# A change to a kernel

A Trainium2 kernel in raw Bass. Each change is traced through the code before it is run; then its result is given, and at the end why.

## The inputs

From the reference program:

~~~python
kernel_name = 'mk_sandwich_d1_jaxref_r8_41a33e'
_drawn_inputs = setup_inputs
def setup_inputs(seed: int=0):
    np.random.seed(seed)
    _w = jnp.asarray
    def _L0_attn_setup():
        import jax, jax.numpy as jnp
        import numpy as np
        DIM = 128
        def _circ_conv(x, key):
            D = x.shape[-1]
            return jnp.fft.irfft(jnp.fft.rfft(x, axis=-1) * jnp.fft.rfft(key), n=D, axis=-1)
        def _circ_corr(x, key):
            D = x.shape[-1]
            return jnp.fft.irfft(jnp.fft.rfft(x, axis=-1) * jnp.conj(jnp.fft.rfft(key)), n=D, axis=-1)
        key = jax.random.key(seed)
        k0, k1, k2 = jax.random.split(key, 3)
        B, T, D = (4, 256, DIM)
        x = jax.random.normal(k0, (B, T, D), dtype=jnp.float32)
        bind_key = jax.random.normal(k1, (D,), dtype=jnp.float32) * 0.02
        unbind_key = jax.random.normal(k2, (D,), dtype=jnp.float32) * 0.02
        gate = jnp.ones((1,), dtype=jnp.float32)
        decay = jnp.asarray(0.9, dtype=jnp.float32)
        return {'x': x, 'bind_key': bind_key, 'unbind_key': unbind_key, 'gate': gate, 'decay': decay}
    _L0_attn_in = _L0_attn_setup()
    def _L0_ffn_setup():
        import jax, jax.numpy as jnp
        import numpy as np
        S, B, H, F, E, K = (256, 4, 128, 512, 8, 2)
        key = jax.random.key(seed)
        k1, k2, k3, k4 = jax.random.split(key, 4)
        scale_h = 1.0 / np.sqrt(H)
        scale_f = 1.0 / np.sqrt(F)
        return {'x': jax.random.normal(k1, (S, B, H), dtype=jnp.float32), 'router_w': jax.random.normal(k2, (H, E), dtype=jnp.float32) * scale_h, 'w1': jax.random.normal(k3, (E, H, F), dtype=jnp.float32) * scale_h, 'w2': jax.random.normal(k4, (E, F, H), dtype=jnp.float32) * scale_f}
    _L0_ffn_in = _L0_ffn_setup()
    _d = {'L0_attn_x': _L0_attn_in['x'], 'L0_attn_bind_key': _L0_attn_in['bind_key'], 'L0_attn_unbind_key': _L0_attn_in['unbind_key'], 'L0_attn_gate': _L0_attn_in['gate'], 'L0_attn_decay': _L0_attn_in['decay'], 'L0_ffn_router_w': _L0_ffn_in['router_w'], 'L0_ffn_w1': _L0_ffn_in['w1'], 'L0_ffn_w2': _L0_ffn_in['w2']}
    _x0 = _d['L0_attn_x']
    _d['L0_attn_x'] = jax.random.normal(jax.random.fold_in(jax.random.key(seed), 1), (4, 512, 128), dtype=_x0.dtype)
    del _x0
    return _d
def setup_inputs(seed=0):
    import zlib
    import numpy as np
    out = dict(_drawn_inputs(seed))
    spreads = {}
    factors = {}
    for name, (base, spread) in spreads.items():
        noise = np.random.default_rng([zlib.crc32(name.encode()), seed]).standard_normal(out[name].shape)
        drawn = base * np.exp(spread * noise) if base else spread * noise
        out[name] = jnp.asarray(drawn.astype(out[name].dtype))
    for name, factor in factors.items():
        out[name] = (out[name] * factor).astype(out[name].dtype)
    return out
~~~

## The kernel

This version passes the check below. Parts that the changes do not touch are left out, as marked.

~~~python
from contextlib import ExitStack
import concourse.bass as bass
from concourse import mybir
P = 128
D = 128
SEQS, SEQ = 4, 512
TOKENS = SEQS * SEQ
TILES = TOKENS // P
CHUNKS = SEQ // P
E, F, K = 8, 512, 2
FC = F // P
EPS = 1e-5
WARMING = 20
LOWEST = -3e38
REGION = TOKENS + P
FULL_BLOCKS = K * TOKENS // P
BLOCKS = (K * TOKENS + E * (P - 1)) // P
SPARE = BLOCKS - FULL_BLOCKS
ROW = D + 2
ADDR, GATE = D, D + 1
RING = 8
ROUNDS = BLOCKS // RING
REST = BLOCKS - ROUNDS * RING
F32 = mybir.dt.float32
I32 = mybir.dt.int32
BF16 = mybir.dt.bfloat16
ALU = mybir.AluOpType
ACT = mybir.ActivationFunctionType
AX = mybir.AxisListType
def build(nc, x_in, keys_in, scalars_in, router_in, w1_in, w2_in, out, slots, returned):
    ctx = ExitStack()
    with ctx:
        def sb(name, shape, dt=F32):
            return ctx.enter_context(nc.sbuf_tensor(name, shape, dt))
        def sem(name):
            return ctx.enter_context(nc.semaphore(name))
        x = sb("x", [P, TILES, D])
        n1 = sb("n1", [P, TILES, D])
        mixed = sb("mixed", [P, TILES, D])
        normed = sb("normed", [P, TILES, D])
        x1 = sb("x1", [P, TILES, D])
        n3 = sb("n3", [P, TILES, D])
        holo_t = sb("holo_t", [P, SEQS, SEQ])
        n3_t = sb("n3_t", [P, SEQS, SEQ])
        rows = sb("rows", [P, TILES, K, ROW])
        slot_of = sb("slot_of", [P, TILES, K], I32)
        w1 = sb("w1", [P, E, F])
        w2 = sb("w2", [P, E, FC, D])
        router = sb("router", [P, E])
        ident = sb("ident", [P, P])
        below = sb("below", [P, P], BF16)
        ones = sb("ones", [P, P], BF16)
        minus_half = sb("minus_half", [P, CHUNKS])
        prefer = sb("prefer", [P, CHUNKS, E])
        region_row = sb("region_row", [P, E])
        step_no = sb("step_no", [P, BLOCKS])
        pads = sb("pads", [P, E + SPARE, ROW])
        scalars = sb("scalars", [P, 2])
        hankel = sb("hankel", [P, 2, P])
        mix = sb("mix", [P, P])
        dpow = sb("dpow", [P, 9])
        dtmp = sb("dtmp", [P, 2])
        toep = [sb(f"toep{i}", [P, 3 * P]) for i in range(2)]
        decay_m = sb("decay_m", [P, SEQ])
        st = [sb(f"st{n}", [P, TILES, 6]) for n in range(4)]
        mv = [sb(f"mv{n}", [P, TILES, 2]) for n in range(4)]
        ve = [sb(f"ve{n}", [P, TILES]) for n in range(4)]
        rstd = [sb(f"rstd{n}", [P, TILES]) for n in range(4)]
        neg_mean = [sb(f"neg_mean{n}", [P, TILES]) for n in range(4)]
        shift = [sb(f"shift{n}", [P, TILES]) for n in range(4)]
        lg = sb("lg", [P, CHUNKS, E])
        lmax = sb("lmax", [P, CHUNKS])
# ... lines 73 to 81 left out
        pick = sb("pick", [P, CHUNKS, K, E])
        picks = sb("picks", [P, SEQS, CHUNKS, E], BF16)
        count = sb("count", [P, E])
        base = sb("base", [P, E])
        place = sb("place", [P, CHUNKS, E])
        chosen = sb("chosen", [P, CHUNKS, K, E])
        slotf = sb("slotf", [P, CHUNKS, K])
        pad_row = sb("pad_row", [P, E], I32)
        cnt_i = sb("cnt_i", [P, E], I32)
        nblk_i = sb("nblk_i", [P, E], I32)
        nblk = sb("nblk", [P, E])
        cum = [sb(f"cum{i}", [P, 4 + E]) for i in range(2)]
        past = sb("past", [P, BLOCKS, E])
        pastn = sb("pastn", [P, BLOCKS, E])
        be = sb("be", [P, BLOCKS])
        bn = sb("bn", [P, BLOCKS])
        bt = sb("bt", [P, BLOCKS])
        block_expert = sb("block_expert", [P, BLOCKS], I32)
        block_row = sb("block_row", [P, BLOCKS], I32)
        xg = [sb(f"xg{i}", [P, ROW]) for i in range(RING)]
        xg_t = [sb(f"xg_t{i}", [P, P]) for i in range(2)]
        w1_now = [sb(f"w1_now{i}", [P, F]) for i in range(2)]
        hid_t = [sb(f"hid_t{i}", [P, FC, P]) for i in range(2)]
        y = [sb(f"y{i}", [P, D]) for i in range(RING)]
        warm = sb("warm", [P, 1])
        yk = sb("yk", [P, TILES, K * D])
        bank = [ctx.enter_context(nc.psum_tensor(f"bank{i}", [P, 512], F32)) for i in range(8)]
        holo_ps, ret_ps, n3t_ps = bank[0:2], bank[2:4], bank[4:6]
# ... lines 110 to 118 left out
        w1_loaded = sem("w1_loaded")
# ... lines 120 to 125 left out
        table_consts = sem("table_consts")
# ... lines 127 to 151 left out
        logits_mm = sem("logits_mm")
        logits_out = sem("logits_out")
        ldif_done = sem("ldif_done")
        exp_done = sem("exp_done")
        picks_done = sem("picks_done")
        rank_mm = sem("rank_mm")
        router_step = sem("router_step")
        slots_done = sem("slots_done")
        gates_done = sem("gates_done")
        dispatched = sem("dispatched")
        pads_ready = sem("pads_ready")
        spare_padded = sem("spare_padded")
        padded = sem("padded")
        pad_rows_done = sem("pad_rows_done")
        table_step = sem("table_step")
        table_done = sem("table_done")
        xg_loaded = [sem(f"xg_loaded{i}") for i in range(RING)]
        xgt_mm = sem("xgt_mm")
        xgt_out = sem("xgt_out")
        w1_ready = sem("w1_ready")
        up_mm = sem("up_mm")
        gelu_done = sem("gelu_done")
        down_mm = sem("down_mm")
        y_done = sem("y_done")
        sends = sem("sends")
        y_sent = [sem(f"y_sent{i}") for i in range(RING)]
        yk_loaded = [sem(f"yk_loaded{i}") for i in range(SEQS)]
        ff_done = sem("ff_done")
        fn_done = sem("fn_done")
# ... lines 181 to 186 left out
        def of_seq(s):
            return slice(CHUNKS * s, CHUNKS * (s + 1))
        def tiles_of(s):
            return range(CHUNKS * s, CHUNKS * (s + 1))
        PAIR = 2
        def wait_normed(engine, first, done, s):
            if s == 0:
                engine.wait_ge(first, CHUNKS)
            else:
                engine.wait_ge(done, CHUNKS * s)
        @block.sync
        def _(sp):
            sp.dma_start(scalars[:], scalars_in).then_inc(scalars_loaded, 16)
            for s in range(SEQS):
                sp.dma_start(x[:, of_seq(s), :], x_tiles[s]).then_inc(x_loaded[s], 16)
            sp.dma_start(router[:], router_in).then_inc(router_loaded, 16)
            sp.wait_ge(pads_ready, 2)
            sp.dma_start(slots[E * REGION:E * REGION + SPARE * P, :].rearrange("(b p) c -> p b c", p=P),
                         pads[:, E:, :]).then_inc(spare_padded, 16)
            sp.wait_ge(pad_rows_done, 1)
            for e in range(E):
                first = sp.value_load(pad_row[0:1, e:e + 1], min_val=0, max_val=E * REGION - P)
                sp.dma_start(slots[bass.ds(first, P), :], pads[:, e, :]).then_inc(padded, 16)
            sp.wait_ge(table_done, 2)
            sp.wait_ge(spare_padded, 16)
            sp.wait_ge(padded, 16 * E)
            sp.wait_ge(dispatched, 16 * TILES * K)
            def load_block(r, j):
                i = j if r is None else r * RING + j
                row = sp.value_load(block_row[0:1, bass.ds(i, 1)], min_val=0,
                                    max_val=E * REGION + (SPARE - 1) * P)
                if r is not None:
                    sp.wait_ge(y_sent[j], r * 16)
                sp.dma_start(xg[j][:], slots[bass.ds(row, P), :]).then_inc(xg_loaded[j], 16)
            for j in range(RING):
                load_block(None, j)
            with sp.Fori(1, ROUNDS) as r:
                for j in range(RING):
                    load_block(r, j)
            for j in range(REST):
                load_block(ROUNDS, j)
            for j in range(RING):
                sp.wait_ge(y_sent[j], 16 * (ROUNDS + (j < REST)))
            back = returned[0:K * TOKENS, :].rearrange("(s c p k) d -> s p c (k d)", c=CHUNKS, p=P, k=K)
            for s in range(SEQS):
                sp.dma_start(yk[:, of_seq(s), :], back[s]).then_inc(yk_loaded[s], 16)
            for s in range(SEQS):
                sp.wait_ge(fo_done, s + 1)
                sp.dma_start(out_tiles[s], normed[:, of_seq(s), :]).then_inc(stored, 16)
            sp.wait_ge(stored, 16 * SEQS)
        @block.gpsimd
        def _(pool):
            pool.memset(toep[0][:], 0.0).then_inc(zeroed, 1)
            pool.wait_ge(zeroed, 1)
            pool.affine_select(out=toep[0][:, P:], in_=toep[0][:, P:], compare_op=ALU.not_equal, fill=1.0, base=0,
                               pattern=[[-1, 2 * P]], channel_multiplier=1).then_inc(toep_start, 1)
            pool.memset(toep[1][:, 0:P], 0.0).then_inc(toep_start, 1)
            pool.wait_ge(sig, 3)
            for b in range(8):
                if b:
                    pool.wait_ge(dpow_done, b)
                pool.tensor_tensor(out=dpow[:, b + 1:b + 2], in0=dpow[:, b:b + 1], in1=dpow[:, b:b + 1],
                                   op=ALU.mult).then_inc(dpow_done, 1)
            pool.memset(minus_half[:], -0.5).then_inc(half_done, 1)
            pool.memset(ident[:], 0.0).then_inc(ident_done, 1)
            pool.wait_ge(ident_done, 1)
            pool.affine_select(out=ident[:], in_=ident[:], compare_op=ALU.not_equal, fill=1.0, base=0,
                               pattern=[[-1, P]], channel_multiplier=1).then_inc(ident_done, 1)
            pool.wait_ge(half_done, 1)
            shifts = [0] * 4
            def one_over_std(s, n, with_shift):
                t = of_seq(s)
                shifts[n] += with_shift
                pool.wait_ge(aggr_done[n], CHUNKS * (s + 1))
                pool.tensor_scalar(ve[n][:, t], mv[n][:, t, 1], EPS, 1.0, ALU.add, ALU.mult).then_inc(eps_added[n], 1)
                if with_shift:
                    pool.tensor_scalar(neg_mean[n][:, t], mv[n][:, t, 0], -1.0, 0.0, ALU.mult, ALU.add) \
                        .then_inc(eps_added[n], 1)
                pool.wait_ge(eps_added[n], s + 1 + shifts[n])
                pool.tensor_tensor(out=rstd[n][:, t], in0=ve[n][:, t], in1=minus_half[:], op=ALU.pow) \
                    .then_inc(rstd_done[n], 1)
                if with_shift:
                    pool.wait_ge(rstd_done[n], s + 1)
                    pool.tensor_tensor(out=shift[n][:, t], in0=neg_mean[n][:, t], in1=rstd[n][:, t], op=ALU.mult) \
                        .then_inc(shift_done[n], 1)
            def dispatch(s, lots):
                pool.wait_ge(slots_done, s + 1)
                pool.wait_ge(gates_done, K * (s + 1))
                pool.wait_ge(rows_copied, K * (s + 1))
                for c, k in lots:
                    t = CHUNKS * s + c
                    pool.indirect_dma_start(
                        out=slots, out_offset=bass.IndirectOffsetOnAxis(ap=slot_of[:, t, k:k + 1], axis=0),
                        in_=rows[:, t, k, :], in_offset=None).then_inc(dispatched, 16)
            lots = [(c, k) for c in range(CHUNKS) for k in range(K)]
            one_over_std(0, 0, False)
            for s in range(1, SEQS):
                one_over_std(s, 0, True)
            pool.memset(below[:], 1.0).then_inc(router_consts, 1)
            pool.memset(ones[:], 1.0).then_inc(router_consts, 1)
            pool.wait_ge(router_consts, 2)
            pool.affine_select(out=below[:], in_=below[:], compare_op=ALU.is_gt, fill=0.0, base=0,
                               pattern=[[1, P]], channel_multiplier=-1).then_inc(router_consts, 1)
            pool.iota(prefer[:], pattern=[[0, CHUNKS], [-1, E]], base=E, channel_multiplier=0,
                      allow_small_or_imprecise_dtypes=True).then_inc(router_consts, 1)
            pool.iota(region_row[:], pattern=[[REGION, E]], base=0, channel_multiplier=0,
                      allow_small_or_imprecise_dtypes=True).then_inc(router_consts, 1)
            pool.memset(count[:], 0.0).then_inc(router_consts, 1)
            pool.iota(rows[:, :, :, ADDR].bitcast(I32), pattern=[[K * P, TILES], [1, K]], base=0,
                      channel_multiplier=K).then_inc(router_consts, 1)
            pool.memset(pads[:], 0.0).then_inc(pads_ready, 1)
            one_over_std(0, 1, False)
            pool.wait_ge(pads_ready, 1)
            pool.iota(pads[:, :, ADDR].bitcast(I32), pattern=[[P, E + SPARE]], base=K * TOKENS,
                      channel_multiplier=1).then_inc(pads_ready, 1)
            pool.iota(step_no[:], pattern=[[1, BLOCKS]], base=0, channel_multiplier=0,
                      allow_small_or_imprecise_dtypes=True).then_inc(table_consts, 1)
            for c in range(2):
                pool.memset(cum[c][:], 0.0).then_inc(table_consts, 1)
            one_over_std(0, 2, False)
            one_over_std(1, 1, False)
            one_over_std(2, 1, False)
            one_over_std(1, 2, True)
            one_over_std(3, 1, False)
            one_over_std(2, 2, True)
            pool.wait_ge(router_consts, 7)
            dispatch(0, lots)
            one_over_std(3, 2, True)
            for s in range(1, SEQS):
                dispatch(s, lots)
            def send(i, j):
                pool.wait_ge(y_done, i + 1 + PAIR)
                pool.sem_inc(sends, 1)
                pool.indirect_dma_start(
                    out=returned,
                    out_offset=bass.IndirectOffsetOnAxis(ap=xg[j][:, ADDR:ADDR + 1].bitcast(I32), axis=0),
                    in_=y[j][:], in_offset=None).then_inc(y_sent[j], 16)
            with pool.Fori(0, ROUNDS) as r:
                for j in range(RING):
# ... lines 326 to 331 left out
        def _(act):
# ... lines 333 to 338 left out
            act.activation(mix[:], mix_ps, ACT.Copy, scale=scalars[:, 0:1]).then_inc(mix_done, 1)
            def normalise(s, n, dst, src, done):
                act.wait_ge(shift_done[n], s + 1 if n == 3 else s)
                for t in tiles_of(s):
                    act.activation(dst[:, t, :], src[:, t, :], ACT.Identity, bias=shift[n][:, t:t + 1],
                                   scale=rstd[n][:, t:t + 1]).then_inc(done, 1)
            def holo_copy(s):
                act.wait_ge(holo_mm, s + 1)
                act.activation(holo_t[:, s, :], holo_ps[s % 2][:], ACT.Copy).then_inc(holo_out, 1)
            def n3t_copy(s):
                act.wait_ge(n3t_mm, s + 1)
                act.activation(n3_t[:, s, :], n3t_ps[s % 2][:], ACT.Copy).then_inc(n3t_out, 1)
            def rows_copy(s):
                wait_normed(act, n3_first, n3_done, s)
                for k in range(K):
                    act.activation(rows[:, of_seq(s), k, 0:D], n3[:, of_seq(s), :], ACT.Copy).then_inc(rows_copied, 1)
            def exps(s):
                act.wait_ge(ldif_done, 2 * (s + 1))
                act.activation(ex[:], ldif[:], ACT.Exp).then_inc(exp_done, 1)
# ... lines 358 to 368 left out
            holo_copy(3)
            act.dma_start(w1[:], w1_in.rearrange("e d f -> d e f")).then_inc(w1_loaded, 16)
            act.dma_start(w2[:], w2_in.rearrange("e (c f) d -> f e c d", f=P)).then_inc(w2_loaded, 16)
            for s in range(SEQS):
# ... lines 373 to 380 left out
            def rows_out(i, k):
                act.wait_ge(xgt_mm, i + 1)
                act.wait_ge(up_mm, i + 1)
                act.activation(xg_t[k % 2][:], xgt_ps[k % 2][:, 0:P], ACT.Copy).then_inc(xgt_out, 1)
            def gelu(i, k):
                act.wait_ge(up_mm, i + 1 + PAIR)
                act.wait_ge(down_mm, i + 1)
                act.activation(hid_t[k % 2][:].rearrange("p c t -> p (c t)"), up_ps[k % 2][:],
                               ACT.Gelu_apprx_tanh).then_inc(gelu_done, 1)
# ... lines 390 to 392 left out
            with act.Fori(0, ROUNDS) as r:
                for j in range(RING):
                    gelu(r * RING + (j + 1), j + 1)
                    rows_out(r * RING + (j + 2), j)
            for j in range(REST):
                if j + 1 < REST:
                    gelu(ROUNDS * RING + j + 1, j + 1)
                if j + 2 < REST:
                    rows_out(ROUNDS * RING + j + 2, j)
            for s in range(2):
                normalise(s, 3, mixed, n1, fn_done)
        @block.tensor
        def _(pe):
            pe.wait_ge(keys_loaded, 32)
            pe.matmul(mix_ps, hankel[:, 0, :], hankel[:, 1, :], start=True, stop=True).then_inc(mix_mm, 1)
            for _ in range(WARMING):
                pe.matmul(bank[5][:, 0:P], hankel[:, 0, :], hankel[:, 1, :], start=True, stop=True)
            pe.wait_ge(decay_m_done, CHUNKS - 1)
            def hologram(s):
                wait_normed(pe, n1_first, n1_done, s)
                if s >= 2:
                    pe.wait_ge(holo_out, s - 1)
                for c in range(CHUNKS):
                    mm = pe.matmul(holo_ps[s % 2][:, P * c:SEQ], n1[:, CHUNKS * s + c, :],
                                   decay_m[:, 0:SEQ - P * c], start=c == 0, stop=c == CHUNKS - 1)
                mm.then_inc(holo_mm, 1)
            def retrieve(s):
                pe.wait_ge(holo_out, s + 1)
                if s >= 2:
                    pe.wait_ge(mixed_done, s - 1)
                for c in range(CHUNKS):
                    mm = pe.matmul(ret_ps[s % 2][:, P * c:P * (c + 1)], holo_t[:, s, P * c:P * (c + 1)], mix[:],
                                   start=True, stop=True)
                mm.then_inc(ret_mm, 1)
            def logits(s):
                wait_normed(pe, n3_first, n3_done, s)
                for c in range(CHUNKS):
                    mm = pe.transpose(n3t_ps[s % 2][:, P * c:P * (c + 1)], n3[:, CHUNKS * s + c, :], ident[:])
                mm.then_inc(n3t_mm, 1)
                pe.wait_ge(n3t_out, s + 1)
                if s:
                    pe.wait_ge(logits_out, s)
                for c in range(CHUNKS):
                    mm = pe.matmul(logit_ps[:, c, :], n3_t[:, s, P * c:P * (c + 1)], router[:],
                                   start=True, stop=True)
                mm.then_inc(logits_mm, 1)
            def ranks(s):
                pe.wait_ge(picks_done, s + 1)
                pe.matmul(rank_ps, below[:], picks[:, s, :, :], start=True, stop=False)
                for c in range(CHUNKS - 1):
                    pe.matmul(rank_ps[:, c + 1:, :], ones[:],
                              picks[:, s, c:c + 1, :].broadcast_to([P, CHUNKS - 1 - c, E]),
                              start=False, stop=c == CHUNKS - 2)
                for c in range(CHUNKS):
                    mm = pe.matmul(total_ps, ones[:], picks[:, s, c, :], start=c == 0, stop=c == CHUNKS - 1)
                mm.then_inc(rank_mm, 1)
# ... lines 449 to 465 left out
            def turn_rows(i, r, j, k):
                pe.wait_ge(xg_loaded[j], r * 16 + 16)
                pe.wait_ge(xgt_out, i + 1)
                pe.transpose(xgt_ps[k % 2][:, 0:P], xg[j][:, 0:D], ident[:]).then_inc(xgt_mm, 1)
            def up(i, k):
                pe.wait_ge(w1_ready, i + 1 + PAIR)
                pe.wait_ge(xgt_out, i + 1 + PAIR)
                pe.wait_ge(gelu_done, i + 1)
                for c in range(FC):
                    mm = pe.matmul(up_ps[k % 2][:, P * c:P * (c + 1)], w1_now[k % 2][:, P * c:P * (c + 1)],
                                   xg_t[k % 2][:], start=True, stop=True)
                mm.then_inc(up_mm, 1)
            def down(i, k):
                e = pe.value_load(block_expert[0:1, bass.ds(i, 1)], min_val=0, max_val=E - 1)
                pe.wait_ge(gelu_done, i + 1 + PAIR)
                pe.wait_ge(y_done, i + 1)
                for c in range(FC):
                    mm = pe.matmul(y_ps[k % 2][:, 0:D], hid_t[k % 2][:, c, :],
                                   w2[:, bass.ds(e, 1), c, :].rearrange("p a f -> p (a f)"),
                                   start=c == 0, stop=c == FC - 1)
                mm.then_inc(down_mm, 1)
            pe.sem_inc(up_mm, PAIR)
            pe.sem_inc(down_mm, PAIR)
            pe.wait_ge(table_done, 2)
            pe.wait_ge(w2_loaded, 16)
            turn_rows(0, 0, 0, 0)
            turn_rows(1, 0, 1, 1)
            up(0, 0)
            with pe.Fori(0, ROUNDS) as r:
                for j in range(RING):
                    up(r * RING + (j + 1), j + 1)
                    turn_rows(r * RING + (j + 2), r + (j + 2) // RING, (j + 2) % RING, j)
                    down(r * RING + j, j)
            for j in range(REST):
                i = ROUNDS * RING + j
                if j + 1 < REST:
                    up(i + 1, j + 1)
# ... lines 503 to 506 left out
        def _(dve):
            dve.wait_ge(dexp_done, 1)
            dve.tensor_scalar(dtmp[:, 1:2], dtmp[:, 0:1], 1.0, None, ALU.add).then_inc(sig, 1)
            dve.wait_ge(sig, 1)
            dve.reciprocal(dpow[:, 0:1], dtmp[:, 1:2]).then_inc(sig, 2)
            def spread(n, s, src):
                for t in tiles_of(s):
                    dve.bn_stats(st[n][:, t, :], src[:, t, :]).then_inc(stats_done[n], 1)
            def aggregate(n, s):
                dve.wait_ge(stats_done[n], CHUNKS * (s + 1))
                for t in tiles_of(s):
                    dve.bn_aggr(mv[n][:, t, :], st[n][:, t, :]).then_inc(aggr_done[n], 1)
            def normalise(s, n, dst, src, done):
                dve.wait_ge(rstd_done[n], s + 1)
                for t in tiles_of(s):
                    dve.tensor_scalar(dst[:, t, :], src[:, t, :], mv[n][:, t, 0:1], rstd[n][:, t:t + 1],
                                      ALU.subtract, ALU.mult).then_inc(done, 1)
            def widen(b):
                dve.wait_ge(dpow_done, b)
                dve.wait_ge(toep_done, b)
                src, sh = toep[b % 2], 1 << b
                dst = toep[(b + 1) % 2][:, P:] if b < 7 else decay_m[:, 0:2 * P]
                dve.scalar_tensor_tensor(out=dst, in0=src[:, P - sh:3 * P - sh], scalar=dpow[:, b:b + 1],
                                         in1=src[:, P:], op0=ALU.mult, op1=ALU.add) \
                    .then_inc(toep_done if b < 7 else decay_m_done, 1)
            dve.wait_ge(toep_start, 2)
            dve.wait_ge(sig, 3)
# ... lines 534 to 547 left out
            def mix_in(s):
                dve.wait_ge(ret_mm, s + 1)
                wait_normed(dve, n1_first, n1_done, s)
                dve.tensor_tensor(out=mixed[:, of_seq(s), :], in0=ret_ps[s % 2][:].rearrange("p (c d) -> p c d", d=D),
                                  in1=n1[:, of_seq(s), :], op=ALU.add).then_inc(mixed_done, 1)
                dve.wait_ge(mixed_done, s + 1)
                yield
                spread(1, s, mixed)
                yield
                aggregate(1, s)
            def residual(s):
                dve.wait_ge(rstd_done[1], s + 1)
                for t in tiles_of(s):
                    dve.tensor_scalar(normed[:, t, :], mixed[:, t, :], mv[1][:, t, 0:1], rstd[1][:, t:t + 1],
                                      ALU.subtract, ALU.mult).then_inc(normed_done, 1)
                    yield
                dve.wait_ge(normed_done, CHUNKS * (s + 1))
                dve.tensor_tensor(out=x1[:, of_seq(s), :], in0=x[:, of_seq(s), :], in1=normed[:, of_seq(s), :],
                                  op=ALU.add).then_inc(x1_done, 1)
                yield
                dve.wait_ge(x1_done, s + 1)
                spread(2, s, x1)
                yield
                aggregate(2, s)
            rstep = [0]
            def step(instruction):
                rstep[0] += 1
                instruction.then_inc(router_step, 1)
            def settled():
                dve.wait_ge(router_step, rstep[0])
            full = [P, CHUNKS, E]
            def wide(v):
                return v.unsqueeze(2).broadcast_to(full)
            def route(s):
                dve.wait_ge(logits_mm, s + 1)
                dve.tensor_copy(lg[:], logit_ps).then_inc(logits_out, 1)
                dve.wait_ge(logits_out, s + 1)
                yield
                step(dve.tensor_reduce(out=lmax[:], in_=lg[:], axis=AX.X, op=ALU.max))
                for k, src, top in ((0, lg, lmax), (1, rest, second)):
                    yield
                    settled()
                    step(dve.tensor_tensor(out=tied[:], in0=src[:], in1=wide(top[:]), op=ALU.is_equal))
                    yield
                    if k == 0:
                        dve.tensor_tensor(out=ldif[:, :, 0:E], in0=lg[:], in1=wide(lmax[:]), op=ALU.subtract) \
                            .then_inc(ldif_done, 1)
                    else:
                        dve.tensor_tensor(out=ldif[:, :, E], in0=second[:], in1=lmax[:], op=ALU.subtract) \
                            .then_inc(ldif_done, 1)
                    settled()
                    step(dve.tensor_tensor(out=ranked[k][:], in0=tied[:], in1=prefer[:], op=ALU.mult))
                    yield
                    settled()
                    step(dve.tensor_reduce(out=best[k][:], in_=ranked[k][:], axis=AX.X, op=ALU.max))
                    yield
                    settled()
                    step(dve.tensor_tensor(out=pick[:, :, k, :], in0=ranked[k][:], in1=wide(best[k][:]),
                                           op=ALU.is_equal))
                    if k == 0:
                        yield
                        settled()
                        step(dve.scalar_tensor_tensor(out=rest[:], in0=pick[:, :, 0, :], scalar=LOWEST, in1=lg[:],
                                                      op0=ALU.mult, op1=ALU.add))
                        yield
                        settled()
                        step(dve.tensor_reduce(out=second[:], in_=rest[:], axis=AX.X, op=ALU.max))
                yield
                settled()
                dve.tensor_tensor(out=picks[:, s, :, :], in0=pick[:, :, 0, :], in1=pick[:, :, 1, :], op=ALU.add) \
                    .then_inc(picks_done, 1)
                step(dve.tensor_tensor(out=base[:], in0=count[:], in1=region_row[:], op=ALU.add))
                yield
                dve.wait_ge(exp_done, s + 1)
                step(dve.tensor_reduce(out=esum[:], in_=ex[:, :, 0:E], axis=AX.X, op=ALU.add))
                dve.wait_ge(rank_mm, s + 1)
                settled()
                step(dve.tensor_tensor(out=place[:], in0=rank_ps,
                                       in1=base[:].unsqueeze(1).broadcast_to(full), op=ALU.add))
                step(dve.reciprocal(einv[:], esum[:]))
                step(dve.tensor_tensor(out=count[:], in0=count[:], in1=total_ps, op=ALU.add))
                settled()
                step(dve.tensor_tensor(out=chosen[:], in0=pick[:], op=ALU.mult,
                                       in1=place[:].unsqueeze(2).broadcast_to([P, CHUNKS, K, E])))
                dve.tensor_copy(rows[:, of_seq(s), 0, GATE], einv[:]).then_inc(gates_done, 1)
                dve.tensor_tensor(out=rows[:, of_seq(s), 1, GATE], in0=ex[:, :, E], in1=einv[:], op=ALU.mult) \
                    .then_inc(gates_done, 1)
                settled()
                step(dve.tensor_reduce(out=slotf[:], in_=chosen[:], axis=AX.X, op=ALU.add))
                settled()
                dve.tensor_copy(slot_of[:, of_seq(s), :], slotf[:]).then_inc(slots_done, 1)
                yield
            def run(*parts):
                parts = list(parts)
                while parts:
                    parts = [p for p in parts if next(p, "ended") != "ended"]
            def chain(*parts):
                for p in parts:
                    yield from p
            run(mix_in(0))
            run(residual(0))
            run(mix_in(1))
            normalise(0, 2, n3, x1, n3_first)
            run(mix_in(2))
            run(residual(1))
            dve.wait_ge(router_consts, 7)
            run(route(0), chain(mix_in(3), residual(2)))
            run(route(1), residual(3))
            run(route(2))
            run(route(3))
            tstep = [0]
            def table(instruction):
                tstep[0] += 1
                instruction.then_inc(table_step, 1)
                dve.wait_ge(table_step, tstep[0])
            settled()
            dve.wait_ge(table_consts, 3)
            dve.tensor_tensor(out=pad_row[:], in0=count[:], in1=region_row[:], op=ALU.add).then_inc(pad_rows_done, 1)
            table(dve.tensor_scalar(cnt_i[:], count[:], float(P - 1), None, ALU.add))
            table(dve.tensor_single_scalar(nblk_i[:], cnt_i[:], 7, ALU.arith_shift_right))
            table(dve.tensor_copy(nblk[:], nblk_i[:]))
            table(dve.tensor_copy(cum[0][:, 4:], nblk[:]))
            for b in range(3):
                src, dst, sh = cum[b % 2], cum[(b + 1) % 2], 1 << b
                table(dve.tensor_tensor(out=dst[:, 4:], in0=src[:, 4:], in1=src[:, 4 - sh:4 - sh + E], op=ALU.add))
            by_block = [P, BLOCKS, E]
            table(dve.tensor_tensor(out=past[:], in0=cum[1][:, 4:].unsqueeze(1).broadcast_to(by_block),
                                    in1=step_no[:].unsqueeze(2).broadcast_to(by_block), op=ALU.is_le))
            table(dve.tensor_reduce(out=be[:], in_=past[:], axis=AX.X, op=ALU.add))
            dve.tensor_scalar(block_expert[:], be[:], float(E - 1), None, ALU.min).then_inc(table_done, 1)
            table(dve.tensor_tensor(out=pastn[:], in0=past[:], in1=nblk[:].unsqueeze(1).broadcast_to(by_block),
                                    op=ALU.mult))
            table(dve.tensor_reduce(out=bn[:], in_=pastn[:], axis=AX.X, op=ALU.add))
            table(dve.tensor_tensor(out=bt[:], in0=step_no[:], in1=bn[:], op=ALU.subtract))
            table(dve.tensor_scalar(bt[:], bt[:], float(P), None, ALU.mult))
            dve.scalar_tensor_tensor(out=block_row[:], in0=be[:], scalar=float(REGION), in1=bt[:],
                                     op0=ALU.mult, op1=ALU.add).then_inc(table_done, 1)
            dve.sem_inc(w1_ready, PAIR)
            dve.sem_inc(y_done, PAIR)
            dve.wait_ge(table_done, 2)
            dve.wait_ge(w1_loaded, 16)
            def fetch(i, k):
                e = dve.value_load(block_expert[0:1, bass.ds(i, 1)], min_val=0, max_val=E - 1)
                dve.wait_ge(up_mm, i + 1)
                dve.tensor_copy(w1_now[k % 2][:], w1[:, bass.ds(e, 1), :].rearrange("p a f -> p (a f)")) \
                    .then_inc(w1_ready, 1)
            def gated(i, r, j):
                dve.wait_ge(down_mm, i + 1 + PAIR)
                if r is not None:
                    dve.wait_ge(y_sent[j], r * 16)
                dve.tensor_scalar(y[j][:], y_ps[j % 2][:, 0:D], xg[j][:, GATE:GATE + 1], None, ALU.mult) \
                    .then_inc(y_done, 1)
            fetch(0, 0)
            fetch(1, 1)
            for j in range(RING):
                fetch(j + 2, j)
                gated(j, None, j)
            with dve.Fori(1, ROUNDS) as r:
                for j in range(RING):
                    fetch(r * RING + (j + 2), j)
                    gated(r * RING + j, r, j)
            for j in range(REST):
                if j + 2 < REST:
                    fetch(ROUNDS * RING + j + 2, j)
                gated(ROUNDS * RING + j, ROUNDS, j)
            for s in range(SEQS):
                dve.wait_ge(yk_loaded[s], 16)
                dve.tensor_tensor(out=n1[:, of_seq(s), :], in0=yk[:, of_seq(s), 0:D], in1=yk[:, of_seq(s), D:2 * D],
                                  op=ALU.add).then_inc(ff_done, 1)
                dve.wait_ge(ff_done, s + 1)
                spread(3, s, n1)
                aggregate(3, s)
            for s in range(SEQS):
# ... lines 721 to 725 left out
                dve.tensor_tensor(out=normed[:, of_seq(s), :], in0=mixed[:, of_seq(s), :], in1=x1[:, of_seq(s), :],
                                  op=ALU.add).then_inc(fo_done, 1)
def kernel(**inputs):
    import numpy as np
# ... lines 730 to 743 left out
    aps = [nc.dram_tensor(n, v.shape, F32, kind="ExternalInput").ap() for n, v in arrays.items()]
    out = nc.dram_tensor("out_dram", (SEQS, SEQ, D), F32, kind="ExternalOutput").ap()
    slots = nc.dram_tensor("slots_dram", [E * REGION + SPARE * P, ROW], F32, kind="Internal").ap()
    returned = nc.dram_tensor("returned_dram", [K * TOKENS + (E + SPARE) * P, D], F32, kind="Internal").ap()
# ... lines 748 to 751 left out
~~~

## The check

Each version is built for the chip and then run in the instruction-level simulator with its race detector on. The run must end, and the outputs must be finite and agree with the reference within bounds. A version can fail by a data race, a semaphore race, a deadlock, NaN or inf, wrong values, a read of memory that it has not written, or a refusal by the build. The simulator fills memory that was never written with NaN and refuses most reads of bytes that still belong to an earlier tile.

## Change 1, to the kernel above

~~~diff
--- before.py
+++ after.py
@@ -15,10 +15,13 @@
 REGION = TOKENS + P
 FULL_BLOCKS = K * TOKENS // P
 BLOCKS = (K * TOKENS + E * (P - 1)) // P
+EARLY_SEQS = 2
+EARLY = -(-(K * EARLY_SEQS * SEQ - E * (P - 1)) // P)
+LATE = BLOCKS - EARLY
 SPARE = BLOCKS - FULL_BLOCKS
 ROW = D + 2
 ADDR, GATE = D, D + 1
-RING = 8
+RING = 10
 ROUNDS = BLOCKS // RING
 REST = BLOCKS - ROUNDS * RING
 F32 = mybir.dt.float32
@@ -53,7 +56,7 @@
         minus_half = sb("minus_half", [P, CHUNKS])
         prefer = sb("prefer", [P, CHUNKS, E])
         region_row = sb("region_row", [P, E])
-        step_no = sb("step_no", [P, BLOCKS])
+        step_no = sb("step_no", [P, LATE])
         pads = sb("pads", [P, E + SPARE, ROW])
         scalars = sb("scalars", [P, 2])
         hankel = sb("hankel", [P, 2, P])
@@ -91,11 +94,14 @@
         nblk_i = sb("nblk_i", [P, E], I32)
         nblk = sb("nblk", [P, E])
         cum = [sb(f"cum{i}", [P, 4 + E]) for i in range(2)]
-        past = sb("past", [P, BLOCKS, E])
-        pastn = sb("pastn", [P, BLOCKS, E])
-        be = sb("be", [P, BLOCKS])
-        bn = sb("bn", [P, BLOCKS])
-        bt = sb("bt", [P, BLOCKS])
+        used = sb("used", [P, E + 1])
+        used_up_to = sb("used_up_to", [P, E + 1])
+        gone = sb("gone", [P, E])
+        past = sb("past", [P, LATE, E])
+        pastn = sb("pastn", [P, LATE, E])
+        be = sb("be", [P, LATE])
+        bn = sb("bn", [P, LATE])
+        bt = sb("bt", [P, LATE])
         block_expert = sb("block_expert", [P, BLOCKS], I32)
         block_row = sb("block_row", [P, BLOCKS], I32)
         xg = [sb(f"xg{i}", [P, ROW]) for i in range(RING)]
@@ -158,12 +164,13 @@
         router_step = sem("router_step")
         slots_done = sem("slots_done")
         gates_done = sem("gates_done")
-        dispatched = sem("dispatched")
+        dispatched = [sem(f"dispatched{i}") for i in range(2)]
         pads_ready = sem("pads_ready")
         spare_padded = sem("spare_padded")
         padded = sem("padded")
         pad_rows_done = sem("pad_rows_done")
         table_step = sem("table_step")
+        early_table_done = sem("early_table_done")
         table_done = sem("table_done")
         xg_loaded = [sem(f"xg_loaded{i}") for i in range(RING)]
         xgt_mm = sem("xgt_mm")
@@ -203,6 +210,17 @@
             sp.wait_ge(pads_ready, 2)
             sp.dma_start(slots[E * REGION:E * REGION + SPARE * P, :].rearrange("(b p) c -> p b c", p=P),
                          pads[:, E:, :]).then_inc(spare_padded, 16)
+            def load_block(r, j):
+                i = j if r is None else r * RING + j
+                row = sp.value_load(block_row[0:1, bass.ds(i, 1)], min_val=0,
+                                    max_val=E * REGION + (SPARE - 1) * P)
+                if r is not None:
+                    sp.wait_ge(y_sent[j], r * 16)
+                sp.dma_start(xg[j][:], slots[bass.ds(row, P), :]).then_inc(xg_loaded[j], 16)
+            sp.wait_ge(early_table_done, 2)
+            sp.wait_ge(dispatched[0], 16 * EARLY_SEQS * CHUNKS * K)
+            for j in range(EARLY):
+                load_block(None, j)
             sp.wait_ge(pad_rows_done, 1)
             for e in range(E):
                 first = sp.value_load(pad_row[0:1, e:e + 1], min_val=0, max_val=E * REGION - P)
@@ -210,15 +228,8 @@
             sp.wait_ge(table_done, 2)
             sp.wait_ge(spare_padded, 16)
             sp.wait_ge(padded, 16 * E)
-            sp.wait_ge(dispatched, 16 * TILES * K)
-            def load_block(r, j):
-                i = j if r is None else r * RING + j
-                row = sp.value_load(block_row[0:1, bass.ds(i, 1)], min_val=0,
-                                    max_val=E * REGION + (SPARE - 1) * P)
-                if r is not None:
-                    sp.wait_ge(y_sent[j], r * 16)
-                sp.dma_start(xg[j][:], slots[bass.ds(row, P), :]).then_inc(xg_loaded[j], 16)
-            for j in range(RING):
+            sp.wait_ge(dispatched[1], 16 * (SEQS - EARLY_SEQS) * CHUNKS * K)
+            for j in range(EARLY, RING):
                 load_block(None, j)
             with sp.Fori(1, ROUNDS) as r:
                 for j in range(RING):
@@ -277,7 +288,7 @@
                     t = CHUNKS * s + c
                     pool.indirect_dma_start(
                         out=slots, out_offset=bass.IndirectOffsetOnAxis(ap=slot_of[:, t, k:k + 1], axis=0),
-                        in_=rows[:, t, k, :], in_offset=None).then_inc(dispatched, 16)
+                        in_=rows[:, t, k, :], in_offset=None).then_inc(dispatched[s >= EARLY_SEQS], 16)
             lots = [(c, k) for c in range(CHUNKS) for k in range(K)]
             one_over_std(0, 0, False)
             for s in range(1, SEQS):
@@ -299,10 +310,12 @@
             pool.wait_ge(pads_ready, 1)
             pool.iota(pads[:, :, ADDR].bitcast(I32), pattern=[[P, E + SPARE]], base=K * TOKENS,
                       channel_multiplier=1).then_inc(pads_ready, 1)
-            pool.iota(step_no[:], pattern=[[1, BLOCKS]], base=0, channel_multiplier=0,
+            pool.iota(step_no[:], pattern=[[1, LATE]], base=0, channel_multiplier=0,
                       allow_small_or_imprecise_dtypes=True).then_inc(table_consts, 1)
             for c in range(2):
                 pool.memset(cum[c][:], 0.0).then_inc(table_consts, 1)
+            pool.memset(used[:], 0.0).then_inc(table_consts, 1)
+            pool.memset(used_up_to[:], 0.0).then_inc(table_consts, 1)
             one_over_std(0, 2, False)
             one_over_std(1, 1, False)
             one_over_std(2, 1, False)
@@ -486,7 +499,7 @@
                 mm.then_inc(down_mm, 1)
             pe.sem_inc(up_mm, PAIR)
             pe.sem_inc(down_mm, PAIR)
-            pe.wait_ge(table_done, 2)
+            pe.wait_ge(early_table_done, 2)
             pe.wait_ge(w2_loaded, 16)
             turn_rows(0, 0, 0, 0)
             turn_rows(1, 0, 1, 1)
@@ -652,40 +665,74 @@
             run(residual(1))
             dve.wait_ge(router_consts, 7)
             run(route(0), chain(mix_in(3), residual(2)))
-            run(route(1), residual(3))
-            run(route(2))
-            run(route(3))
             tstep = [0]
             def table(instruction):
                 tstep[0] += 1
                 instruction.then_inc(table_step, 1)
                 dve.wait_ge(table_step, tstep[0])
-            settled()
-            dve.wait_ge(table_consts, 3)
-            dve.tensor_tensor(out=pad_row[:], in0=count[:], in1=region_row[:], op=ALU.add).then_inc(pad_rows_done, 1)
-            table(dve.tensor_scalar(cnt_i[:], count[:], float(P - 1), None, ALU.add))
-            table(dve.tensor_single_scalar(nblk_i[:], cnt_i[:], 7, ALU.arith_shift_right))
-            table(dve.tensor_copy(nblk[:], nblk_i[:]))
-            table(dve.tensor_copy(cum[0][:, 4:], nblk[:]))
-            for b in range(3):
-                src, dst, sh = cum[b % 2], cum[(b + 1) % 2], 1 << b
-                table(dve.tensor_tensor(out=dst[:, 4:], in0=src[:, 4:], in1=src[:, 4 - sh:4 - sh + E], op=ALU.add))
-            by_block = [P, BLOCKS, E]
-            table(dve.tensor_tensor(out=past[:], in0=cum[1][:, 4:].unsqueeze(1).broadcast_to(by_block),
-                                    in1=step_no[:].unsqueeze(2).broadcast_to(by_block), op=ALU.is_le))
-            table(dve.tensor_reduce(out=be[:], in_=past[:], axis=AX.X, op=ALU.add))
-            dve.tensor_scalar(block_expert[:], be[:], float(E - 1), None, ALU.min).then_inc(table_done, 1)
-            table(dve.tensor_tensor(out=pastn[:], in0=past[:], in1=nblk[:].unsqueeze(1).broadcast_to(by_block),
-                                    op=ALU.mult))
-            table(dve.tensor_reduce(out=bn[:], in_=pastn[:], axis=AX.X, op=ALU.add))
-            table(dve.tensor_tensor(out=bt[:], in0=step_no[:], in1=bn[:], op=ALU.subtract))
-            table(dve.tensor_scalar(bt[:], bt[:], float(P), None, ALU.mult))
-            dve.scalar_tensor_tensor(out=block_row[:], in0=be[:], scalar=float(REGION), in1=bt[:],
-                                     op0=ALU.mult, op1=ALU.add).then_inc(table_done, 1)
-            dve.sem_inc(w1_ready, PAIR)
-            dve.sem_inc(y_done, PAIR)
-            dve.wait_ge(table_done, 2)
-            dve.wait_ge(w1_loaded, 16)
+            def running_sums():
+                table(dve.tensor_copy(cum[0][:, 4:], nblk[:]))
+                yield
+                for b in range(3):
+                    src, dst, sh = cum[b % 2], cum[(b + 1) % 2], 1 << b
+                    table(dve.tensor_tensor(out=dst[:, 4:], in0=src[:, 4:], in1=src[:, 4 - sh:4 - sh + E],
+                                            op=ALU.add))
+                    yield
+            def fill_table(first, blocks, skip, done):
+                by_block = [P, blocks, E]
+                table(dve.tensor_tensor(out=past[:, 0:blocks, :],
+                                        in0=cum[1][:, 4:].unsqueeze(1).broadcast_to(by_block),
+                                        in1=step_no[:, 0:blocks].unsqueeze(2).broadcast_to(by_block), op=ALU.is_le))
+                yield
+                table(dve.tensor_reduce(out=be[:, 0:blocks], in_=past[:, 0:blocks, :], axis=AX.X, op=ALU.add))
+                yield
+                dve.tensor_scalar(block_expert[:, first:first + blocks], be[:, 0:blocks], float(E - 1), None,
+                                  ALU.min).then_inc(done, 1)
+                table(dve.tensor_tensor(out=pastn[:, 0:blocks, :], in0=past[:, 0:blocks, :],
+                                        in1=skip[:].unsqueeze(1).broadcast_to(by_block), op=ALU.mult))
+                yield
+                table(dve.tensor_reduce(out=bn[:, 0:blocks], in_=pastn[:, 0:blocks, :], axis=AX.X, op=ALU.add))
+                yield
+                table(dve.scalar_tensor_tensor(out=bt[:, 0:blocks], in0=step_no[:, 0:blocks], scalar=used[:, 0:1],
+                                               in1=bn[:, 0:blocks], op0=ALU.add, op1=ALU.subtract))
+                yield
+                table(dve.tensor_scalar(bt[:, 0:blocks], bt[:, 0:blocks], float(P), None, ALU.mult))
+                yield
+                dve.scalar_tensor_tensor(out=block_row[:, first:first + blocks], in0=be[:, 0:blocks],
+                                         scalar=float(REGION), in1=bt[:, 0:blocks], op0=ALU.mult, op1=ALU.add) \
+                    .then_inc(done, 1)
+                yield
+            def early_table():
+                settled()
+                dve.wait_ge(table_consts, 5)
+                table(dve.tensor_copy(cnt_i[:], count[:]))
+                yield
+                table(dve.tensor_single_scalar(nblk_i[:], cnt_i[:], 7, ALU.arith_shift_right))
+                yield
+                table(dve.tensor_copy(nblk[:], nblk_i[:]))
+                yield
+                yield from running_sums()
+                yield from fill_table(0, EARLY, nblk, early_table_done)
+                dve.wait_ge(early_table_done, 2)
+                table(dve.tensor_scalar(used_up_to[:, 1:], cum[1][:, 4:], float(EARLY), None, ALU.min))
+                yield
+                table(dve.tensor_tensor(out=used[:, 0:E], in0=used_up_to[:, 1:], in1=used_up_to[:, 0:E],
+                                        op=ALU.subtract))
+                yield
+            def late_table():
+                settled()
+                dve.tensor_tensor(out=pad_row[:], in0=count[:], in1=region_row[:], op=ALU.add) \
+                    .then_inc(pad_rows_done, 1)
+                table(dve.tensor_scalar(cnt_i[:], count[:], float(P - 1), None, ALU.add))
+                yield
+                table(dve.tensor_single_scalar(nblk_i[:], cnt_i[:], 7, ALU.arith_shift_right))
+                yield
+                table(dve.tensor_tensor(out=nblk[:], in0=nblk_i[:], in1=used[:, 0:E], op=ALU.subtract))
+                table(dve.tensor_tensor(out=gone[:], in0=nblk[:], in1=used[:, 0:E], op=ALU.add))
+                table(dve.tensor_tensor(out=gone[:], in0=gone[:], in1=used[:, 1:], op=ALU.subtract))
+                yield
+                yield from running_sums()
+                yield from fill_table(EARLY, LATE, gone, table_done)
             def fetch(i, k):
                 e = dve.value_load(block_expert[0:1, bass.ds(i, 1)], min_val=0, max_val=E - 1)
                 dve.wait_ge(up_mm, i + 1)
@@ -697,9 +744,23 @@
                     dve.wait_ge(y_sent[j], r * 16)
                 dve.tensor_scalar(y[j][:], y_ps[j % 2][:, 0:D], xg[j][:, GATE:GATE + 1], None, ALU.mult) \
                     .then_inc(y_done, 1)
+            def early_blocks():
+                for j in range(EARLY - 2):
+                    fetch(j + 2, j)
+                    yield
+                    gated(j, None, j)
+                    yield
+            run(route(1), residual(3))
+            run(route(2), early_table())
+            dve.sem_inc(w1_ready, PAIR)
+            dve.sem_inc(y_done, PAIR)
+            dve.wait_ge(w1_loaded, 16)
             fetch(0, 0)
             fetch(1, 1)
-            for j in range(RING):
+            run(route(3))
+            run(early_blocks(), chain(late_table()))
+            dve.wait_ge(table_done, 2)
+            for j in range(EARLY - 2, RING):
                 fetch(j + 2, j)
                 gated(j, None, j)
             with dve.Fori(1, ROUNDS) as r:
~~~

### Trace

1. The hunks, in order.
   - Constants: EARLY_SEQS, EARLY and LATE are new, and RING goes from 8 to 10.
   - `step_no`, `past`, `pastn`, `be`, `bn` and `bt` shrink to LATE. `used`, `used_up_to` and `gone` are new.
   - `dispatched` becomes a pair of semaphores, and `early_table_done` is new.
   - The SP queue loads the first EARLY blocks before the pads, and the others after `table_done`.
   - Pool picks a `dispatched` semaphore by sequence and adds two memsets to `table_consts`.
   - PE waits `early_table_done` where it waited `table_done`.
   - The vector queue splits the table into early and late parts. It moves `sem_inc(w1_ready)`, `sem_inc(y_done)`, `fetch(0, 0)` and `fetch(1, 1)` ahead of `run(route(3))`, and runs the first blocks beside the late table.

2. Constants. BLOCKS = (4096 + 1016) // 128 = 39 and SPARE = 7. EARLY = ceil((2048 - 1016) / 128) = ceil(8.06) = 9, and LATE = 30. ROUNDS = 3, REST = 9, and 3 * 10 + 9 = 39. RING is even, so `k % 2` keeps its parity over rounds. After two sequences 2048 rows are placed. At most 127 per expert fall outside full blocks, so at least 9 full blocks exist.

3. Space. Does RING = 10 fit? The two extra `xg` and `y` buffers add 2 * (520 + 512) = 2064 bytes, while `past` and `pastn` each lose 288. The large buffers are eight of 8192 bytes, `rows` 16640, `w1`, `w2` and `yk` 16384 each, and `pads` 7800, which is 139128 bytes. The rings add 10320, and the hidden and weight copies about 8 KiB. The remaining printed tensors together add less than 20 KiB, which leaves the sum well under the roughly 208 KiB that the Trainium skill's SBUF page calls usable.

4. Early table contents. Does it read `count` after only two sequences? `run(route(2), early_table())` takes one step of `route(2)`, then `early_table` copies `count` into `cnt_i` and waits `table_step`. `route(2)` updates `count` only near its end, so the copy sees sequences 0 and 1. `table_consts` reaches 1 + 2 + 2 = 5, matching the wait, so `used` is zero when `bt` reads it. The shift by 7 counts full blocks, and three passes end in `cum[1]`. Block n gets the row of its expert's own nth full block.

5. Late table arithmetic. Let rem be total blocks minus used. `gone[e]` = rem[e] + used[e] - used[e+1]. Then step + used[0] minus the `gone` of the passed experts telescopes to step minus their rem, plus used[be]. That skips the blocks consumed early. For be = 8, used[8] stays at the memset's zero, so spare blocks start at local zero. At most 39 - 32 = 7 are spare. The values are right.

6. Early SP loads against DRAM writes. Blocks 0 to 8 lie in whole blocks filled by sequences 0 and 1, covered by `sp.wait_ge(dispatched[0], 16 * EARLY_SEQS * CHUNKS * K)`, which is 256 = 16 indirect DMAs times 16. Later dispatches write at or above the count after two sequences, and pads at or above the final count. The actual rows are disjoint, and only the full semaphore value is used, as the DMA page requires.

7. `block_expert` on PE. Does `down(9)` read column 9 before the late table wrote it, now that PE no longer waits `table_done`? `up(9)` waits `w1_ready` at 12, which needs 2 plus fetches 0 to 9. `early_blocks` issues fetches 2 to 8 (j = 0 to 6), and `fetch(9)` follows `dve.wait_ge(table_done, 2)`. PE issues `up(9)` before `down(9)`, so this read is ordered.

8. The moved fetches. `fetch(0, 0)` contains `dve.wait_ge(up_mm, i + 1)`, so it needs `up_mm` at 1, and `fetch(1, 1)` needs 2. What raises `up_mm` first? The increments printed are `pe.sem_inc(up_mm, PAIR)` and the `then_inc(up_mm, 1)` at the end of `up`. Every call of `up` stands after the `sem_inc`, so that line must run first.

9. Where does PE reach `pe.sem_inc(up_mm, PAIR)`? The calls of `logits` and `ranks` are in left-out lines 449 to 465, or possibly elsewhere, so their place has to be derived. In the passing kernel PE ran `sem_inc(up_mm)`, `sem_inc(down_mm)` and then at once `wait_ge(table_done, 2)`. `table_done` needed `route(3)` finished, and `route(3)` waits `rank_mm` at 4, raised by the fourth `ranks` call. Had that call stood after the `table_done` wait, the passing kernel would have hung. Nothing stands between the three printed lines, so `ranks(3)` precedes `pe.sem_inc(up_mm, PAIR)`. The diff does not move any of this; only the waited semaphore changes.

10. What does `ranks(3)` need? Its first line is `pe.wait_ge(picks_done, s + 1)`, which is 4. `picks_done` is raised once per `route(s)`, by the `picks` add on the vector queue. After `route(0)`, `route(1)` and `route(2)` it is 3. The fourth increment is in `run(route(3))`, now placed after `fetch(0, 0)` and `fetch(1, 1)`.

11. The cycle by hand. Vector: `route(2)` and the early table end, `w1_ready` = 2, `y_done` = 2, the `w1_loaded` wait passes, and then `fetch(0, 0)` waits `up_mm` >= 1 with `up_mm` = 0. PE: at latest it stops in `ranks(3)` at `picks_done` >= 4 with the value 3. `sem_inc(up_mm)` is behind that wait in PE's own stream, and `route(3)` is behind the `up_mm` wait in the vector stream. The reordering that the Trainium skill's TensorE page describes only pulls weight loads ahead of matmuls, so it gives no way past a semaphore wait. Neither side can move.

12. Could another queue break it? ACT waits on `up_mm` and never raises it in the printed lines, and SP and Pool do not touch it or `picks_done`. Before the change `fetch(0, 0)` stood after `route(3)` and the whole table, when PE had already passed its `ranks` calls, so the wait was harmless there.

13. Remaining places. `nblk_i` (int32) minus `used` (fp32) is a mixed-dtype vector operation; the Trainium skill says integer operands are converted to fp32, and these counts are small. `gone` is rewritten in place with a `table_step` wait between. The `early_blocks` chain would progress only once `fetch(0)` had passed.

14. Weighing. The tables, ring sizes and slot ranges hold up. The `up_mm` and `picks_done` cycle depends on no timing or data, since both waits are fixed by program order, and it comes before any block is computed. The forecast is a hang: the vector queue at `fetch(0, 0)` and PE at `ranks(3)`.

Verdict before the run: it deadlocks (chance of passing: 3 in 100).

### Result

The version deadlocked.

~~~text
DeadlockException: Deadlock detected!
simulate(): machine quiescent with 22 timeline(s) still parked — deadlock:
  Core 0: PE waits for DVE, DVE waits for PE.
  The program has branches, so an instruction said to be still to come may never run.
  Core 0: PE is stuck at I-1448 (Matmult, kernel.py:454): picks_done (Sem159) is 3 and must be >= 4. DVE I-2910 (TensorTensor, kernel.py:630) would add 1, but comes 21 instructions
~~~

## Trying a fix

Step 11 of the trace found this: PE stands in ranks(3) with picks_done at 3 of 4, and DVE at I-2910, the fourth picks add, sits behind fetch(0, 0). The priming of up_mm must come before PE's router work.

~~~diff
--- before.py
+++ after.py
@@ -417,4 +417,5 @@
         @block.tensor
         def _(pe):
+            pe.sem_inc(up_mm, PAIR)
             pe.wait_ge(keys_loaded, 32)
             pe.matmul(mix_ps, hankel[:, 0, :], hankel[:, 1, :], start=True, stop=True).then_inc(mix_mm, 1)
@@ -498,5 +499,4 @@
                                    start=c == 0, stop=c == FC - 1)
                 mm.then_inc(down_mm, 1)
-            pe.sem_inc(up_mm, PAIR)
             pe.sem_inc(down_mm, PAIR)
             pe.wait_ge(early_table_done, 2)
~~~

With up_mm primed at 2 before any PE wait, both moved fetches pass, and route(3) can raise picks_done to 4. The total and every later threshold stay the same, and the w1_now buffers have no earlier reader. What remains is risk that the hang hid: early loads beside later scatters to slots, and block matmuls beside route(3)'s PSUM reads, whose bank layout is partly left out. A pass is likelier than not. Chance of passing: 72 in 100.

The patched version passed the check.

The run confirms that priming `up_mm` at the head of PE's stream ends the hang and hides no second fault in the simulator; the patched version was not run on a chip. The patch cures the fault and adds no order: the moved fetches and the early blocks stay, and nothing of the change is given up. The priming did not have to precede all of PE's router work: ahead of the `picks_done` wait in `ranks(3)` is enough for this cycle. Running `run(route(3))` before the fetches would also break it, but would give up part of the move.

## Why change 1 failed

The rule comes from the code: an increment behind a wait in one stream cannot satisfy a wait that precedes what the first wait needs. Before the change `fetch(0, 0)` stood after all four routes, so PE could always reach its starting credit. A chip would hang too (not run): the debugging page of the Trainium skill lists unsatisfiable semaphore waits as a cause of hangs.

The trace in hindsight. Steps 8 to 11 hold and decided it. Step 9 could not see the `ranks` calls, which are not in the printed lines, but derived their place from the passing kernel. In step 12 the claim about Pool also reaches left-out lines, and the one about ACT is limited to the printed lines. The last sentence of step 4 is wrong as worded: n is the number of the block in the table, and the code takes the full blocks of the experts before it from n, so the row is that of its expert's full block n minus that sum. Apart from that, the patched version supports steps 2 to 7 and 13 in the simulator only.

To carry over. When a wait is moved earlier on one engine, find where the increment that brings its semaphore to the awaited count stands in the other engine's stream, and check that no wait ahead of that increment needs, directly or through a further engine, work now placed behind the moved wait; starting credits given by `sem_inc` count as such increments.
